# Closing phase of the expert feed-forward timetable, and the semaphore counts that guard the second-layer expert weights

A Trainium2 kernel in raw Bass, reviewed for correctness before it was run.

## The reference

~~~python
import numpy as np
import jax
import jax.numpy as jnp
def _softmax(x, axis=-1):
    return jax.nn.softmax(x, axis=axis)
def _gelu(x):
    return jax.nn.gelu(x, approximate=True)
def _silu(x):
    return jax.nn.silu(x)
def _sigmoid(x):
    return jax.nn.sigmoid(x)
def _layernorm(x, axis=-1, eps=1e-05):
    m = jnp.mean(x, axis=axis, keepdims=True)
    v = jnp.var(x, axis=axis, keepdims=True)
    return (x - m) / jnp.sqrt(v + eps)
def _scatter_add(tgt, idx, src, axis=0):
    return tgt.at[idx].add(src)
def _segment_sum(src, seg, n):
    return jax.ops.segment_sum(src, seg, n)
kernel_name = 'mk_sandwich_d1_jaxref_r4_d6cbc8'
def setup_inputs(seed: int=0):
    np.random.seed(seed)
    _w = jnp.asarray
    def _L0_attn_setup():
        import jax, jax.numpy as jnp
        import numpy as np
        B, T, D, N, R = (2, 512, 256, 16, 64)
        key = jax.random.key(seed)
        ks = jax.random.split(key, 8)
        sc = 0.02
        return {'x': jax.random.normal(ks[0], (B, T, D), jnp.float32), 'W_in': jax.random.normal(ks[1], (2 * D, D), jnp.float32) * sc, 'conv_w': jax.random.normal(ks[2], (D, 3), jnp.float32) * sc, 'W_x': jax.random.normal(ks[3], (R + 2 * N, D), jnp.float32) * sc, 'W_dt': jax.random.normal(ks[4], (D, R), jnp.float32) * sc, 'b_dt': jnp.ones((D,), jnp.float32), 'A_log': jnp.full((D, N), -2.0, jnp.float32), 'D_param': jnp.ones((D,), jnp.float32), 'W_C': jax.random.normal(ks[5], (D, N), jnp.float32) * sc, 'W_out': jax.random.normal(ks[6], (D, D), jnp.float32) * sc}
    _L0_attn_in = _L0_attn_setup()
    def _L0_ffn_setup():
        import jax, jax.numpy as jnp
        import numpy as np
        TOP_K = 2
        key = jax.random.key(seed)
        ks = jax.random.split(key, 6)
        B, S, H, F, E = (4, 512, 256, 1024, 8)
        x = jax.random.normal(ks[0], (B, S, H), dtype=jnp.float32)
        gate_w = jax.random.normal(ks[1], (E, H), dtype=jnp.float32) * 0.02
        W1 = jax.random.normal(ks[2], (E, H, F), dtype=jnp.float32) * (1.0 / np.sqrt(H))
        b1 = jnp.zeros((E, F), dtype=jnp.float32)
        W2 = jax.random.normal(ks[3], (E, F, H), dtype=jnp.float32) * (1.0 / np.sqrt(F))
        b2 = jnp.zeros((E, H), dtype=jnp.float32)
        sW1 = jax.random.normal(ks[4], (H, F), dtype=jnp.float32) * (1.0 / np.sqrt(H))
        sb1 = jnp.zeros((F,), dtype=jnp.float32)
        sW2 = jax.random.normal(ks[5], (F, H), dtype=jnp.float32) * (1.0 / np.sqrt(F))
        sb2 = jnp.zeros((H,), dtype=jnp.float32)
        return {'x': x, 'gate_w': gate_w, 'W1': W1, 'b1': b1, 'W2': W2, 'b2': b2, 'sW1': sW1, 'sb1': sb1, 'sW2': sW2, 'sb2': sb2}
    _L0_ffn_in = _L0_ffn_setup()
    _d = {'L0_attn_x': _L0_attn_in['x'], 'L0_attn_W_in': _L0_attn_in['W_in'], 'L0_attn_conv_w': _L0_attn_in['conv_w'], 'L0_attn_W_x': _L0_attn_in['W_x'], 'L0_attn_W_dt': _L0_attn_in['W_dt'], 'L0_attn_b_dt': _L0_attn_in['b_dt'], 'L0_attn_A_log': _L0_attn_in['A_log'], 'L0_attn_D_param': _L0_attn_in['D_param'], 'L0_attn_W_C': _L0_attn_in['W_C'], 'L0_attn_W_out': _L0_attn_in['W_out'], 'L0_ffn_gate_w': _L0_ffn_in['gate_w'], 'L0_ffn_W1': _L0_ffn_in['W1'], 'L0_ffn_b1': _L0_ffn_in['b1'], 'L0_ffn_W2': _L0_ffn_in['W2'], 'L0_ffn_b2': _L0_ffn_in['b2'], 'L0_ffn_sW1': _L0_ffn_in['sW1'], 'L0_ffn_sb1': _L0_ffn_in['sb1'], 'L0_ffn_sW2': _L0_ffn_in['sW2'], 'L0_ffn_sb2': _L0_ffn_in['sb2']}
    _x0 = _d['L0_attn_x']
    _d['L0_attn_x'] = jax.random.normal(jax.random.fold_in(jax.random.key(seed), 1), (4, 1024, 256), dtype=_x0.dtype)
    del _x0
    return _d
def reference(L0_attn_x, L0_attn_W_in, L0_attn_conv_w, L0_attn_W_x, L0_attn_W_dt, L0_attn_b_dt, L0_attn_A_log, L0_attn_D_param, L0_attn_W_C, L0_attn_W_out, L0_ffn_gate_w, L0_ffn_W1, L0_ffn_b1, L0_ffn_W2, L0_ffn_b2, L0_ffn_sW1, L0_ffn_sb1, L0_ffn_sW2, L0_ffn_sb2):
    def _L0_attn_ref(x, W_in, conv_w, W_x, W_dt, b_dt, A_log, D_param, W_C, W_out):
        import jax, jax.numpy as jnp
        import numpy as np
        B, T, D, N, R = (2, 512, 256, 16, 64)
        xz = jnp.einsum('btd,ed->bte', x, W_in)
        xc, z = jnp.split(xz, 2, axis=-1)
        xp = jnp.pad(xc, ((0, 0), (1, 1), (0, 0)))
        xconv = xp[:, :-2] * conv_w[:, 0] + xp[:, 1:-1] * conv_w[:, 1] + xp[:, 2:] * conv_w[:, 2]
        xs = jax.nn.silu(xconv)
        x_dbl = jnp.einsum('btd,ed->bte', xs, W_x)
        dt_param = x_dbl[..., :R]
        Bp = x_dbl[..., R:R + N]
        Cp = x_dbl[..., R + N:]
        dt = jax.nn.softplus(dt_param @ W_dt.T + b_dt) + 1e-05
        A_disc = jnp.exp(-jnp.exp(A_log)[None, None] * dt[..., None])
        Bx = Bp[:, :, None, :] * dt[..., None] * xs[..., None]
        C = Cp @ W_C.T
        def step(s, inp):
            A_t, Bx_t = inp
            s = A_t * s + Bx_t
            return (s, s.sum(-1))
        s0 = jnp.zeros((x.shape[0], D, N), x.dtype)
        _, ssum = jax.lax.scan(step, s0, (A_disc.transpose(1, 0, 2, 3), Bx.transpose(1, 0, 2, 3)))
        ssum = ssum.transpose(1, 0, 2)
        y = C * ssum + D_param * xs
        return jnp.einsum('btd,ed->bte', y, W_out) * jax.nn.silu(z)
    def _L0_ffn_ref(x, gate_w, W1, b1, W2, b2, sW1, sb1, sW2, sb2):
        import jax, jax.numpy as jnp
        import numpy as np
        TOP_K = 2
        B, S, H = x.shape
        E = gate_w.shape[0]
        x_flat = x.reshape(-1, H)
        logits = x_flat @ gate_w.T
        probs = jax.nn.softmax(logits.astype(jnp.float32), axis=-1)
        top_w, sel = jax.lax.top_k(probs, TOP_K)
        top_w = top_w / jnp.sum(top_w, axis=-1, keepdims=True)
        combine = jnp.sum(jax.nn.one_hot(sel, E, dtype=top_w.dtype) * top_w[..., None], axis=1)
        combine = combine.astype(x.dtype)
        h = jax.nn.gelu(jnp.einsum('th,ehf->tef', x_flat, W1) + b1[None], approximate=False)
        y = jnp.einsum('tef,efh->teh', h, W2) + b2[None]
        out = jnp.einsum('teh,te->th', y, combine)
        sh = jax.nn.gelu(x_flat @ sW1 + sb1, approximate=False)
        out = out + sh @ sW2 + sb2
        return out.reshape(B, S, H)
    x = L0_attn_x
    x = x + _layernorm(_L0_attn_ref(_layernorm(x, axis=-1), L0_attn_W_in, L0_attn_conv_w, L0_attn_W_x, L0_attn_W_dt, L0_attn_b_dt, L0_attn_A_log, L0_attn_D_param, L0_attn_W_C, L0_attn_W_out), axis=-1)
    x = x + _layernorm(_L0_ffn_ref(_layernorm(x, axis=-1), L0_ffn_gate_w, L0_ffn_W1, L0_ffn_b1, L0_ffn_W2, L0_ffn_b2, L0_ffn_sW1, L0_ffn_sb1, L0_ffn_sW2, L0_ffn_sb2), axis=-1)
    return x
_drawn_inputs = setup_inputs
def setup_inputs(seed=0):
    import zlib
    import numpy as np
    out = dict(_drawn_inputs(seed))
    spreads = {'L0_attn_b_dt': (1.0, 0.6),
     'L0_attn_A_log': (-2.0, 0.6),
     'L0_attn_D_param': (1.0, 0.2),
     'L0_ffn_b1': (0.0, 0.1),
     'L0_ffn_b2': (0.0, 0.1),
     'L0_ffn_sb1': (0.0, 0.1),
     'L0_ffn_sb2': (0.0, 0.1)}
    factors = {'L0_attn_W_x': 50.436, 'L0_attn_W_dt': 64.0, 'L0_attn_W_C': 47.309}
    for name, (base, spread) in spreads.items():
        noise = np.random.default_rng([zlib.crc32(name.encode()), seed]).standard_normal(out[name].shape)
        drawn = base * np.exp(spread * noise) if base else spread * noise
        out[name] = jnp.asarray(drawn.astype(out[name].dtype))
    for name, factor in factors.items():
        out[name] = (out[name] * factor).astype(out[name].dtype)
    return out
~~~

## The kernel before

This version failed with a data race:

~~~text
RaceCondition: Single-core race (core 0)
READ(w20_152) without proper synchronization with prior op WRITE(w20_152) that updates got_w20 to 48, but this READ only waited on got_w20 >= 32. The prior op is SDMA packets on HWDGE queue of SP (qSPDynamicHW) engines 0,1,2,3,4,5,6,7,8,9,10,11,12,13,14,15 (#71 on engine 0).
Prior Instruction I-12477 :  SP DMACopy out=[dt.float32@w20_152_set:[[2048, 128], [256, 8], [1, 256]], R64[SP_bcreg0_lo:SP_bcreg0_hi]] in=[dt.float32@W2_set:R[SP_tmp_12475][[256, 128], [32768, 8], [1, 256]], R64[SP_bcreg0_lo:SP_bcreg0_hi]] queue=qSPDynamicHW mode=Copy oob_is_err=True cce_op=AluOpType.bypass single_packet=False ant_dge_precooked=True  update:S[got_w20]+=16
Current Instruction I-948 :  PE Matmult wait:S[got_w20]>=32 out=[dt.float32@psum_set+3072:[[4096, 128], [1, 256]]] in=[dt.float32@w20_152_set:[[2048, 128], [1, 256]], dt.float32@hT1_134_set:[[2048, 128], [1, 128]]] start_tensor_calc=True stop_tensor_calc=False tile_size=(128, 128) tile_position=(0, 0) 
~~~

Parts that the change does not touch are left out, as marked.

~~~python
import itertools
from contextlib import ExitStack
import concourse.bass as bass
from concourse import mybir
T, D, F, E, NB, TB = 4096, 256, 1024, 8, 4, 1024
NC, TC = 8, 512
NTOK = T // 128
QUOTA = [0] + [-(-(2 * TC * (i + 1) - E * 127) // 128) for i in range(1, NC)]
QUOTA = [0] + [QUOTA[i] - QUOTA[i - 1] for i in range(1, NC)]
NHALF = (2 * T + E * 127) // 128
NHALF += NHALF % 2
QUOTA[NC - 1] = NHALF - sum(QUOTA[:NC - 1])
LISTED = [sum(QUOTA[:i + 1]) for i in range(NC)]
NDUO = NHALF // 2
LROWS = E * (T // 128) + 32
CI, CT, CO, CM8, CBASE, CFIRST, CIOTA, CMH, CEP = 0, 128, 256, 384, 392, 400, 408, 432, 440
CW = 441
AHEAD = 4
NA, NS = 5, 5
NG, NID, NW, NV = 4, 12, 3, 2
FIRST_POST, LAST_POST, FIRST_PREP, LAST_PREP = 1, 17, 4, 29
LATE = 6
WAITING = 6
NGEN, NALL = 5, 8
def timetable():
# ... lines 26 to 42 left out
    def room(n):
        while len(open_uses) > room_for[0] - n:
            yield
    def normalised(kind, i, split):
# ... lines 47 to 103 left out
    def main(i):
# ... lines 105 to 107 left out
        for k in range(32):
            if k + AHEAD < 32:
                say("decay", i, k + AHEAD)
            if k % 2 == 0 and k < 30:
                say("spread", i, k // 2 + 1)
            if k % 2 == 0:
# ... lines 114 to 116 left out
    def post(i):
# ... lines 118 to 144 left out
        posted.add(i)
        if i < LATE:
            waiting_s.extend([("s", i, 0), ("s", i, 1)])
        yield
    def route(i):
# ... lines 150 to 166 left out
        yield
    waiting_s, duos = [], [0]
    fetched = {"rows": 0, "w1": 0, "w2": 0}
    ready_at, turned, upped, downed = {}, [0], [0], [0]
    def fetch():
        while fetched["rows"] < min(listed[0], 2 * turned[0] + NG):
# ... lines 173 to 176 left out
            fetched["rows"] += 1
        while fetched["w1"] < min(listed[0], 2 * upped[0] + NW):
            h = fetched["w1"]
            say("fetch1", h)
            ready_at[h] = max(ready_at.get(h, 0), now[0] + WAITING)
            fetched["w1"] += 1
        while fetched["w2"] < min(listed[0], 2 * downed[0] + NV):
            say("fetch2", fetched["w2"])
            fetched["w2"] += 1
    def pick():
        fetch()
        m = duos[0]
        duo = (m < NDUO and fetched["rows"] >= 2 * m + 2 and fetched["w1"] >= 2 * m + 2
               and now[0] >= ready_at[2 * m + 1])
        after_duo = bool(groups) and groups[-1][0] == "d"
        if waiting_s and (not duo or len(waiting_s) >= 4 or (after_duo and not direct[0])):
            groups.append(waiting_s.pop(0))
        elif duo:
            duos[0] += 1
            groups.append(("d", m))
        elif m == NDUO and late_s:
            groups.append(late_s.pop(0))
        else:
            return None
        return len(groups) - 1
    late_s = [("s", i, q) for i in range(LATE, NC) for q in range(2)]
    def down(n):
        yield from room(2)
        g = next(use)
        for part in range(4):
            say("down", n, part, g)
            yield
        say("down_out", n, g)
        if groups[n][0] == "d":
            downed[0] += 1
            later(1, "scatter", n)
        elif groups[n][1] < LATE:
            later(1, "store", n)
        fetch()
    def feed_forward():
        behind, n = None, None
        while True:
            if n is None:
                n = pick()
                if n is None:
# ... lines 222 to 224 left out
                    else:
                        if not late_s and duos[0] == NDUO and not waiting_s:
                            return
                        yield
# ... lines 229 to 251 left out
            turn = None
            if coming is not None and groups[coming][0] == "d":
                yield from room(2)
                turn = (groups[coming][1], next(use))
                say("turn", *turn)
                yield
                say("turn_out", *turn)
                turned[0] += 1
                fetch()
            if behind is not None:
                yield from down(behind)
            behind, n = n, coming
    def part(side, n):
        for _ in range(n):
            next(side, None)
    def length(gen):
        n = sum(1 for _ in gen)
        rows.clear()
        posted.clear()
        open_uses.clear()
        waiting_s.clear()
        return n
    n_prep, n_post = length(prep(1)), length(post(1))
    use = itertools.count()
    beside = feed_forward()
    routing = (step for i in range(NC) for step in route(i))
    for _ in prep(0):
        pass
    for i in range(NC):
        ahead = prep(i + 1) if i + 1 < NC else iter(())
        behind = post(i - 1) if i else iter(())
        done_post = done_prep = 0
        for k, _ in enumerate(main(i)):
            tick()
            if k >= FIRST_POST:
                want = min(n_post, -(-n_post * (k + 1 - FIRST_POST) // (LAST_POST + 1 - FIRST_POST)))
                part(behind, want - done_post)
                done_post = max(want, done_post)
            if k >= FIRST_PREP:
                want = min(n_prep, -(-n_prep * (k + 1 - FIRST_PREP) // (LAST_PREP + 1 - FIRST_PREP)))
                part(ahead, want - done_prep)
                done_prep = max(want, done_prep)
            part(routing, 1)
            if i:
                part(beside, 1 if i < 3 else 1 + k % 2)
        part(behind, 99)
        part(ahead, 99)
    for _ in post(NC - 1):
        tick()
        part(beside, 2)
    direct[0], room_for[0] = True, NALL
    say("widen")
    while listed[0] < NHALF:
        next(routing)
        tick()
        part(beside, 1)
    for n, _ in enumerate(beside):
        tick()
        if late_s and n % 8 == 4 and n // 8 < NC:
            say("load_s", n // 8)
        if duos[0] == NDUO and len(late_s) < 4:
            break
    while agenda:
        tick()
    say("load_z")
    final = finishing(say)
    for n, _ in enumerate(beside):
        tick()
        if 6 <= n < 6 + (NC - LATE) + 2 * LATE:
            part(final, 1)
    for _ in final:
        pass
    return rows, groups
def finishing(say):
    for i in range(LATE, NC):
        say("premix", i)
        yield
    order = list(range(NC))
    for n, i in enumerate(order):
        if i < LATE:
            say("mix", i)
        say("stats", 4, i)
        yield
        if n:
            say("normal", 4, order[n - 1], False)
        say("scales", 4, i)
        if n:
            say("result", order[n - 1])
        yield
    say("normal", 4, order[-1], True)
    say("result", order[-1])
TAKING = {"xT", "nT", "xc", "z", "dtc", "bp", "dt", "cmat", "wout", "logit", "count", "turn", "up", "down"}
GIVING = {"xT_out", "nT_out", "conv", "z_out", "dtc_out", "split", "dt_sum", "yadd", "gated", "lg_out",
          "place", "turn_out", "up_out", "down_out"}
TOP, WEIGH, PLACE, SELECT = 13, 3, 7, 18
def used(step, a):
    return a[2] if step == "up_out" else a[-1]
def emptied(step, a):
    i, n = (*a, 0, 0)[:2]
    if step in ("xT", "nT", "z"):
        return step + "_out", 2 * i + n + 1
    if step == "xc":
        return "conv", 6 * i + 3 * n + 3
    if step == "dtc":
        return "dtc_out", i + 1
    if step == "bp":
        return "split", 4 * i + 4
    if step == "dt":
        return "dt_done", 2 * i + n + 1
    if step == "cmat":
        return "yadd", 2 * i + n + 1
    if step == "wout":
        return "gated", 2 * i + n + 1
    if step == "logit":
        return "lg_out", i + 1
    if step == "count":
        return "place", PLACE * (i + 1)
    if step == "turn":
        return "turn_out", i + 1
    if step == "up":
        return "up_out", 4 * i + n + 1
    if step == "down" and n == 3:
        return "down_out", i + 1
def banks():
    where, turns, before, held, last, at, size = {}, {}, {}, set(), {}, -1, NGEN
    for step, *a in PLAN:
        if step == "widen":
            size = NALL
        elif step in TAKING and a[-1] not in where:
            g = a[-1]
            assert len(held) < size
            at = (at + 1) % size
            while at in held:
# ... lines 385 to 394 left out
PLAN, GROUPS = timetable()
EMPTIED = {row[-1]: e for row in PLAN if (e := emptied(row[0], row[1:]))}
BANK, TURN, BEFORE = banks()
NTH = {group: n for n, group in enumerate(GROUPS)}
DOWN = {row[1]: row[3] for row in PLAN if row[0] == "down"}
TURNED = {row[1]: row[2] for row in PLAN if row[0] == "turn"}
APART = sum(row[0] == "gelu" for row in PLAN)
assert all(row[1] < APART for row in PLAN if row[0] == "gelu")
def stored():
    value, slot = {}, {(kind, k): 0 for kind in "sd" for k in range(3)}
    for n, group in enumerate(GROUPS):
        slot[group[0], n % 3] += 32 if group[0] == "d" else 16 if group[1] < LATE else 0
        value[n] = slot[group[0], n % 3]
    return value
STORED = stored()
def act_tiles(split):
    return (0, 2) if split else range(4)
def build(nc, x, W_inT, conv_w, W_xT, W_dtT, b_dt, A_log, D_param, W_CT, W_outT, gate_wT,
          W1, b1, W2, b2, sW1, sb1, sW2, sb2, cst, sel, vals, out):
    f32, bf16, i32, u32 = mybir.dt.float32, mybir.dt.bfloat16, mybir.dt.int32, mybir.dt.uint32
    ALU, ACT, AX = mybir.AluOpType, mybir.ActivationFunctionType, mybir.AxisListType
    x1_d = nc.dram_tensor("x1_d", [T, D], f32, kind="Internal").ap()
    xn_d = nc.dram_tensor("xn_d", [T, D], f32, kind="Internal").ap()
    sh_d = nc.dram_tensor("sh_d", [T, D], f32, kind="Internal").ap()
    z_d = nc.dram_tensor("z_d", [2 * T, D], f32, kind="Internal").ap()
    list_d = nc.dram_tensor("list_d", [LROWS * 128, 2], i32, kind="Internal").ap()
    lists = list_d.rearrange("(r p) w -> p r w", p=128)
    with ExitStack() as ctx:
# ... lines 423 to 430 left out
        def sem(name):
            return ctx.enter_context(nc.semaphore(name))
        def rows8(a):
            return a.rearrange("(j p) d -> p j d", p=128)
        C = put("C", [128, CW])
        SEL = put("SEL", [96, 16], bf16)
# ... lines 437 to 440 left out
        VAL = put("VAL", [128, 64, 2], i32)
# ... lines 442 to 459 left out
        ID = [put(f"ID{i}", [128, 2], i32) for i in range(NID)]
        pr, oh1, oh2, eq, pos = (put(f"r{i}", [128, 4, 8]) for i in range(5))
        M = put("M", [128, 5, 8])
# ... lines 463 to 477 left out
        G = [put(f"G{i}", [128, 256]) for i in range(NG)]
        XT = [put(f"XT{i}", [128, 2, 2, 128]) for i in range(2)]
        bb1 = [put(f"bb1{i}", [128, 8]) for i in range(NW)]
        bb2 = [put(f"bb2{i}", [128, D]) for i in range(NV)]
        weights = at[0]
        w1 = [put(f"w1{i}", [128, 2, F]) for i in range(NW)]
        w2 = [put(f"w2{i}", [128, 8, D]) for i in range(NV)]
        kept = at[0]
        PADS = put("PADS", [128, LROWS, 2], i32)
# ... lines 487 to 496 left out
        A = [put(f"A{i}", [128, 512]) for i in range(NA)]
        S0 = [[put(f"Ssum{i}{c}", [128, 512]) for c in range(2)] for i in range(2)]
        S = [put(f"S{i}", [128, 512]) for i in range(NS)]
# ... lines 500 to 507 left out
        SS = [put(f"SS{n}", [128, 2, 256]) for n in range(2 * LATE)]
        Z = [[put(f"Z{n}{k}", [128, 2, 256]) for k in range(2)] for n in range((roof - at[0]) // 4096)]
        at[0] = weights
        Z += [[put(f"Z{n}{k}", [128, 2, 256]) for k in range(2)] for n in range(len(Z), 16)]
        assert at[0] <= kept
        PSUM = ctx.enter_context(nc.psum_tensor("psum", [128, 8 * 512], f32))
        PS = [PSUM[:, 512 * i:512 * i + 512] for i in range(8)]
        BB, UB = PS[0:2], PS[2]
# ... lines 516 to 543 left out
        got_g = [sem(f"got_g{i}") for i in range(NG)]
        got_w1 = [sem(f"got_w1{i}") for i in range(NW)]
        got_w2 = [sem(f"got_w2{i}") for i in range(NV)]
        turn_out = sem("turn_out")
        st_y, st_sh = ([sem(f"stored_{k}{i}") for i in range(3)] for k in "ys")
# ... lines 549 to 568 left out
        def _(eng):
# ... lines 570 to 574 left out
            for step, *a in PLAN:
# ... lines 576 to 691 left out
                        t = eng.matmul(ps[:, 8 * j + 8:40], ones, M[:, j:j + 1, :].to_broadcast([128, 4 - j, 8]),
                                       start=False, stop=j == 3)
                    t.then_inc(full[BANK[g]], 1)
                elif step == "turn":
                    m, g = a
                    ps = take(g)
                    for k in range(2):
                        h = 2 * m + k
                        eng.wait_ge(got_g[h % NG], 16 * (h // NG + 1))
                        for c in range(2):
                            t = eng.transpose(ps[:, 256 * k + 128 * c:256 * k + 128 * c + 128],
                                              G[h % NG][:, 128 * c:128 * c + 128], ident)
                    t.then_inc(full[BANK[g]], 1)
                elif step == "up":
                    n, u, g = a
                    kind, *what = GROUPS[n]
                    ps = take(g)
                    if kind == "s":
                        i, q = what
                        if n == 0:
                            eng.wait_ge(got_s, 64)
                        for f in range(2):
                            for k in range(2):
                                t = eng.matmul(ps[:, 256 * f:256 * f + 256],
                                               s1[:, k, 128 * (2 * u + f):128 * (2 * u + f) + 128],
                                               nT[i % 3][:, k, 256 * q:256 * q + 256], start=k == 0, stop=k == 1)
                    else:
                        m, = what
                        h, f0 = 2 * m + u // 2, 4 * (u % 2)
                        if u == 0:
                            eng.wait_ge(turn_out, m + 1)
                        if u % 2 == 0:
                            eng.wait_ge(got_w1[h % NW], 32 * (h // NW + 1))
                        for f in range(4):
                            for k in range(2):
                                t = eng.matmul(ps[:, 128 * f:128 * f + 128],
                                               w1[h % NW][:, k, 128 * (f0 + f):128 * (f0 + f) + 128],
                                               XT[m % 2][:, u // 2, k, :], start=k == 0, stop=k == 1)
                    t.then_inc(full[BANK[g]], 1)
                elif step == "down":
                    n, part, g = a
                    kind, *what = GROUPS[n]
                    k = part // 2
                    if part == 0:
                        take(g)
                        if n < APART:
                            eng.wait_ge(gelu, n + 1)
                        else:
                            eng.wait_ge(up_out, 4 * n + 4)
                    if kind == "s":
                        w = s2
                    else:
                        h = 2 * what[0] + k
                        w = w2[h % NV]
                        if part % 2 == 0:
                            eng.wait_ge(got_w2[h % NV], 32 * (h // NW + 1))
                    for f in range(4 * (part % 2), 4 * (part % 2) + 4):
                        t = eng.matmul(bank(g)[:, 256 * k:256 * k + 256], hT[n % 2][:, f, 128 * k:128 * k + 128],
                                       w[:, f, :], start=f == 0, stop=f == 7)
                    if part == 3:
                        t.then_inc(full[BANK[g]], 1)
        @block.vector
        def _(eng):
            def into(kind, i, j):
                if kind == 4:
                    return Z[2 * i + j // 2][0][:, j % 2, :]
                return {1: xnb, 2: gb, 3: nb}[kind][:, j, :]
            def of(kind, i, j):
                if kind == 4:
                    return Z[2 * i + j // 2][0][:, j % 2, :]
                return {1: xnb, 2: gb, 3: gb}[kind][:, j, :]
            def scales(kind, i):
                eng.wait_ge(rstd[kind], i + 1)
                if i >= 2:
                    eng.wait_ge(norma[kind], act_normals(kind, i - 2))
                eng.scalar_tensor_tensor(nm[kind][i % 2], mv[kind][:, :, 0], -1.0, rs[kind][i % 2],
                                         ALU.mult, ALU.mult).then_inc(nmd[kind], 1)
            def apply(kind, i):
                eng.wait_ge(nmd[kind], i + 1)
                for j in (1, 3):
                    eng.tensor_scalar(into(kind, i, j), of(kind, i, j), rs[kind][i % 2][:, j:j + 1],
                                      nm[kind][i % 2][:, j:j + 1], ALU.mult, ALU.add).then_inc(normv[kind], 1)
            done = {}
            def one(s, i):
                i.then_inc(s, 1)
                done[s] = done.get(s, 0) + 1
                eng.wait_ge(s, done[s])
            def over_e(v):
                return v.unsqueeze(2).to_broadcast([128, 4, 8])
            def over_j(v, n=4):
                return v.unsqueeze(1).to_broadcast([128, n, 8])
            def best(score, m, oh):
                one(top, eng.reduce_max(m, score, axis=AX.X))
                one(top, eng.tensor_tensor(eq, score, over_e(m), ALU.is_equal))
                one(top, eng.tensor_tensor(eq, eq, over_j(iom8), ALU.mult))
                one(top, eng.tensor_reduce(ix, eq, axis=AX.X, op=ALU.min))
                one(top, eng.tensor_tensor(oh, over_e(ix), over_j(iom8), ALU.is_equal))
            eng.wait_ge(got_c, 48)
            for step, *a in PLAN:
                if step == "stats":
                    kind, b = a
                    n = 4
                    if kind == 1 and b == 0:
                        eng.wait_ge(got_hx, 64)
                        eng.bn_stats(stats[4][0:8, 0, :], hx[0:8, :]).then_inc(edge_mv, 1)
                        eng.wait_ge(edge_mv, 1)
                        eng.bn_aggr(mv[4][0:8, 0, :], stats[4][0:8, 0, :]).then_inc(edge_mv, 1)
                        eng.wait_ge(edge_mv, 2)
                        eng.tensor_scalar(rs[4][0][0:8, 0:1], mv[4][0:8, 0, 1:2], eps[0:8], None,
                                          ALU.add).then_inc(edge_mv, 1)
                    for j in range(n):
                        if kind == 1 and j % 2 == 0:
                            eng.wait_ge(got_x[j // 2], 16 * (b + 1))
                        elif kind == 2 and j == 0:
                            eng.wait_ge(gated, 2 * b + 2)
                        elif kind == 3 and j % 2 == 0:
                            if b == NC - 1:
                                eng.wait_ge(x1v, j // 2 + 1)
                            else:
                                eng.wait_ge(x1p, 2 * b + j // 2 + 1)
                        elif kind == 4 and j % 2 == 0:
                            if b < LATE:
                                eng.wait_ge(mix, 2 * (2 * b + j // 2) + 2)
                            else:
# ... lines 816 to 827 left out
                elif step == "normal":
                    kind, b, both = a
                    if kind == 1 and b == 0:
                        eng.wait_ge(edge_mv, 4)
                        eng.scalar_tensor_tensor(nm[4][0][0:8, 0:1], mv[4][0:8, 0, 0:1], -1.0, rs[4][0][0:8, 0:1],
# ... lines 833 to 846 left out
                elif step == "conv":
                    i, c, g = a
                    p, ps = xs[i % 2][:, c, :], bank(g)
                    if c == 0 and i >= 2:
                        eng.wait_ge(u_done, 2 * (i - 1))
                    eng.wait_ge(full[BANK[g]], TURN[g])
# ... lines 853 to 876 left out
                elif step == "mult":
# ... lines 878 to 881 left out
                    for c in range(2):
                        if n == 0:
                            eng.wait_ge(u_done, 2 * i + c + 1)
                        if m and c == 0:
                            eng.wait_ge(scan, 2 * m - 1)
                        eng.tensor_tensor(bb if c else UB, us[i % 2][:, c, :], bb, ALU.mult).then_inc(mult, 1)
# ... lines 888 to 963 left out
                                                 bank(g)[:, 0:32].rearrange("p (j e) -> p j e", j=4), ALU.add))
                    one(place, eng.tensor_tensor(oh1, oh1, pos, ALU.mult))
                    one(place, eng.tensor_tensor(oh2, oh2, pos, ALU.mult))
                    one(place, eng.reduce_sum(posf[:, 0:4], oh1, axis=AX.X))
                    one(place, eng.reduce_sum(posf[:, 4:8], oh2, axis=AX.X))
                    one(place, eng.tensor_copy(posi[:, 8 * i:8 * i + 8], posf))
                    one(place, eng.tensor_tensor(filled, filled, bank(g)[:, 32:40], ALU.add))
                    assert done[place] == PLACE * (i + 1)
                elif step == "select":
                    i, = a
                    q, sl, end = QUOTA[i], slice(LISTED[i] - QUOTA[i], LISTED[i]), i == NC - 1
                    one(select, eng.tensor_scalar(fi, filled, 127.0 if end else 0.0, None, ALU.add))
                    one(select, eng.tensor_scalar(fi, fi, 7, None, ALU.logical_shift_right))
                    one(select, eng.tensor_copy(ff_, fi))
                    one(select, eng.tensor_tensor(av, ff_, begun, ALU.subtract))
                    one(select, eng.tensor_tensor_scan(te, ones[:, 0:8], av, 0.0, ALU.mult, ALU.add))
                    one(select, eng.tensor_tensor(ts, te, av, ALU.subtract))
                    one(select, eng.tensor_tensor(vv, begun, ts, ALU.subtract))
                    one(select, eng.tensor_tensor(dv[:, 0:7], vv[:, 1:8], vv[:, 0:7], ALU.subtract))
                    one(select, eng.tensor_scalar(dv[:, 7:8], vv[:, 7:8], -1.0, float(E * T // 128), ALU.mult, ALU.add))
                    one(select, eng.tensor_tensor(ge[:, 0:q, :], iota[:, 0:q].unsqueeze(2).to_broadcast([128, q, 8]),
                                                  over_j(te, q), ALU.is_ge))
                    one(select, eng.reduce_sum(ef[:, 0:q], ge[:, 0:q, :], axis=AX.X))
                    one(select, eng.tensor_scalar(texp[:, sl], ef[:, 0:q], 7.0, None, ALU.min))
                    one(select, eng.tensor_tensor(ge[:, 0:q, :], ge[:, 0:q, :], over_j(dv, q), ALU.mult))
                    one(select, eng.reduce_sum(ad[:, 0:q], ge[:, 0:q, :], axis=AX.X))
                    one(select, eng.scalar_tensor_tensor(trow[:, sl], ad[:, 0:q], vv[:, 0:1], iota[:, 0:q], ALU.add, ALU.add))
                    one(select, eng.tensor_scalar(xx, ts, -1.0, float(q), ALU.mult, ALU.add))
                    one(select, eng.scalar_tensor_tensor(xx, xx, 0.0, av, ALU.max, ALU.min))
                    one(select, eng.tensor_tensor(begun, begun, xx, ALU.add))
                    assert done[select] == SELECT * i
                elif step == "turn_out":
                    m, g = a
                    eng.wait_ge(full[BANK[g]], TURN[g])
                    if m >= 2:
                        eng.wait_ge(up_out, 4 * NTH["d", m - 2] + 4)
                    eng.tensor_copy(XT[m % 2].rearrange("p k c t -> p (k c t)"), bank(g)).then_inc(turn_out, 1)
                elif step == "down_out":
                    n, g = a
                    kind, *what = GROUPS[n]
                    eng.wait_ge(full[BANK[g]], TURN[g])
                    if n == 0:
                        eng.wait_ge(got_s, 64)
                    if kind == "s" and what[0] >= LATE:
                        i, q = what
                        eng.wait_ge(premix, 4 * (i - LATE) + 2 * q + 2)
                        to = Z[2 * i + q][0]
                        eng.tensor_tensor(to.rearrange("p j d -> p (j d)"), to.rearrange("p j d -> p (j d)"), bank(g),
                                          ALU.add).then_inc(down_out, 1)
                    else:
                        wait_stored(eng, n - 3)
                        for k in range(2):
                            bias = sb2t
                            if kind == "d":
                                h = 2 * what[0] + k
                                eng.wait_ge(got_w2[h % NV], 32 * (h // NW + 1))
                                bias = bb2[h % NV]
                            t = eng.tensor_tensor(y[n % 3][:, k, :], bias, bank(g)[:, 256 * k:256 * k + 256], ALU.add)
                        t.then_inc(down_out, 1)
                elif step == "premix":
                    i, = a
                    eng.wait_ge(weigh, WEIGH * NC)
                    for n in (2 * i, 2 * i + 1):
                        eng.wait_ge(got_z[n], 32)
                        for k in range(2):
                            for j in range(2):
                                t = eng.scalar_tensor_tensor(Z[n][0][:, j, :], Z[n][k][:, j, :],
                                                             wts[:, k, 2 * n + j:2 * n + j + 1],
                                                             Z[n][0][:, j, :] if k else sb2t, ALU.mult, ALU.add)
                            t.then_inc(premix, 1)
                            eng.wait_ge(premix, 4 * (i - LATE) + 2 * (n - 2 * i) + k + 1)
                elif step == "mix":
                    i, = a
                    for n in (2 * i, 2 * i + 1):
                        eng.wait_ge(got_z[n], 32)
                        eng.wait_ge(got_l[i], 64)
                        if n == 0:
                            eng.wait_ge(weigh, WEIGH * NC)
                        for k in range(2):
                            for j in range(2):
                                t = eng.scalar_tensor_tensor(SS[n][:, j, :] if k == 0 else Z[n][0][:, j, :],
                                                             Z[n][k][:, j, :], wts[:, k, 2 * n + j:2 * n + j + 1],
                                                             SS[n][:, j, :], ALU.mult, ALU.add)
                            t.then_inc(mix, 1)
                            eng.wait_ge(mix, 2 * n + k + 1)
                elif step == "result":
                    i, = a
                    for q in range(2):
                        n = 2 * i + q
                        if i == NC - 1:
                            eng.wait_ge(norma[4], act_normals(4, i - 1) + q + 1)
                            eng.wait_ge(normv[4], q + 1)
                        else:
                            eng.wait_ge(norma[4], 4 * i + 2 * q + 2)
                        eng.wait_ge(got_l[i], 64 if i < LATE else 32)
                        eng.tensor_tensor(X1[n], X1[n], Z[n][0], ALU.add).then_inc(resd, 1)
        @block.scalar
        def _(eng):
            def exp_ln():
                eng.preload_act_table_set("natural_log_exp_and_others")
            def evacuate(g):
                eng.wait_ge(full[BANK[g]], TURN[g])
                return bank(g)
            exp_ln()
            eng.wait_ge(got_v, 128)
            eng.activation(nea, nea, ACT.Exp).then_inc(nea_exp, 1)
            for step, *a in PLAN:
                if step == "normal":
                    kind, b, both = a
                    eng.wait_ge(nmd[kind], b + 1)
                    if kind == 3 and b:
                        eng.wait_ge(st_xn, 16 * b)
                        eng.wait_ge(nT_out, 2 * b)
# ... lines 1077 to 1083 left out
                elif step == "xT_out":
# ... lines 1085 to 1088 left out
                    ps = evacuate(g)
                    if i and c == 0:
                        eng.wait_ge(z_out, 2 * i)
                        eng.wait_ge(conv, 6 * i)
                    eng.copy(xnT[:, c, :], ps).then_inc(xT_out, 1)
                elif step == "z_out":
                    i, q, g = a
                    ps = evacuate(g)
                    if i >= 2 and q == 0:
                        eng.wait_ge(gated, 2 * (i - 1))
                    eng.copy(zs[i % 2][:, 2 * q:2 * q + 2, :], ps.rearrange("p (j d) -> p j d", j=2)).then_inc(z_out, 1)
# ... lines 1100 to 1127 left out
                elif step == "dt_out":
                    i, c, g = a
                    ps = evacuate(g)
                    if c == 0 and i >= 2:
                        eng.wait_ge(u_done, 2 * (i - 1))
                    eng.activation(dts[i % 2][:, c, :], ps, ACT.Relu, bias=bdt[:, c:c + 1]).then_inc(dt_out, 1)
# ... lines 1134 to 1153 left out
                elif step == "nT_out":
                    i, c, g = a
                    ps = evacuate(g)
                    if i >= 3 and c == 0:
                        eng.wait_ge(up_out, 4 * NTH["s", i - 3, 1] + 4)
                        eng.wait_ge(lg_out, i - 2)
# ... lines 1160 to 1168 left out
                elif step == "up_out":
# ... lines 1170 to 1172 left out
                    ps = evacuate(g)
                    if n >= 2 and u == 0:
                        eng.wait_ge(full[BANK[DOWN[n - 2]]], TURN[DOWN[n - 2]])
                    if kind == "s":
                        if n == 0 and u == 0:
                            eng.wait_ge(got_s, 64)
                        for f in range(2):
                            t = eng.activation(hT[n % 2][:, 2 * u + f, :], ps[:, 256 * f:256 * f + 256], fn,
                                               bias=sb1t[:, 2 * u + f:2 * u + f + 1])
                    else:
                        k, f0 = u // 2, 4 * (u % 2)
                        h = 2 * what[0] + k
                        eng.wait_ge(got_w1[h % NW], 32 * (h // NW + 1))
                        for f in range(4):
                            t = eng.activation(hT[n % 2][:, f0 + f, 128 * k:128 * k + 128], ps[:, 128 * f:128 * f + 128],
                                               fn, bias=bb1[h % NW][:, f0 + f:f0 + f + 1])
                    t.then_inc(up_out, 1)
                elif step == "gelu":
# ... lines 1191 to 1195 left out
        def _(eng):
# ... lines 1197 to 1200 left out
            for step, *a in PLAN:
                if step == "stats":
                    kind, b = a
                    n = 4
                    if kind == 1 and b == 0:
                        eng.wait_ge(edge_mv, 3)
                        eng.tensor_tensor(rs[4][0][0:8, 0:1], rs[4][0][0:8, 0:1], mhalf[0:8, 0:1],
                                          ALU.pow).then_inc(edge_mv, 1)
                    eng.wait_ge(statd[kind], 3 * b + 3)
                    eng.tensor_tensor(rs[kind][b % 2][:, 0:n], rs[kind][b % 2][:, 0:n], mhalf[:, 0:n],
                                      ALU.pow).then_inc(rstd[kind], 1)
                    if kind == 1 and b == 0:
                        eng.wait_ge(nea_exp, 1)
                        eng.tensor_scalar(nea, nea, -1.0, None, ALU.mult).then_inc(nea_neg, 1)
# ... lines 1215 to 1277 left out
        def _(eng):
# ... lines 1279 to 1310 left out
            for step, *a in PLAN:
# ... lines 1312 to 1351 left out
                elif step == "fetch1":
                    h, = a
                    if h >= NW:
                        eng.wait_ge(up_out, 4 * NTH["d", (h - NW) // 2] + 2 * ((h - NW) % 2) + 2)
                    eng.wait_ge(select, SELECT * chunk_of(h))
                    e = eng.value_load(texp[0:1, h:h + 1], min_val=0, max_val=E - 1)
                    eng.dma_start(w1[h % NW], w1v[bass.ds(e, 1)].squeeze(0)).then_inc(got_w1[h % NW], 16)
                    eng.dma_start(bb1[h % NW], b1[bass.ds(e, 1)].squeeze(0)).then_inc(got_w1[h % NW], 16)
                elif step == "fetch2":
                    h, = a
                    if h >= NV:
                        eng.wait_ge(down_out, NTH["d", (h - NV) // 2] + 1)
                    eng.wait_ge(select, SELECT * chunk_of(h))
                    e = eng.value_load(texp[0:1, h:h + 1], min_val=0, max_val=E - 1)
                    eng.dma_start(w2[h % NV], w2v[bass.ds(e, 1)].squeeze(0)).then_inc(got_w2[h % NV], 16)
                    eng.dma_start(bb2[h % NV], b2[bass.ds(e, 1)].to_broadcast([128, D])).then_inc(got_w2[h % NV], 16)
                elif step == "load_s":
                    i, = a
# ... lines 1370 to 1373 left out
                    for q in range(2):
                        n = 2 * i + q
                        if i < LATE:
                            wait_stored(eng, NTH["s", i, q])
                            eng.dma_start(SS[n], rows8(sh_d[256 * n:256 * n + 256, :])).then_inc(got_l[i], 16)
                        eng.dma_start(X1[n], rows8(x1_d[256 * n:256 * n + 256, :])).then_inc(got_l[i], 16)
                elif step == "load_z":
                    for m in range(NDUO - 3, NDUO):
                        wait_stored(eng, NTH["d", m])
                    for n in [*range(2 * LATE, 16), *range(2 * LATE)]:
                        for k in range(2):
                            r0 = T * k + 256 * n
# ... lines 1386 to 1394 left out
def kernel(**inputs):
# ... lines 1396 to 1435 left out
    aps = {n: nc.dram_tensor(n, v.shape, mb.dt.from_np(v.dtype), kind="ExternalInput").ap()
           for n, v in arrays.items()}
    out = nc.dram_tensor("out", (NB, TB, D), mb.dt.float32, kind="ExternalOutput").ap()
# ... lines 1439 to 1442 left out
~~~

## The change

The second-layer expert weights rotate through `NV` = 2 buffers, so the waits of the matmul and of the bias add are now computed from `NV`. The closing phase loads the scattered expert rows only after the last expert pair has gone through its down projection and its scatter has been issued. The two late chunks are then premixed straight away, so that the four remaining shared-expert groups can add onto them. The weighted mix and the final normalisation of the other chunks are spread over the steps of those groups.

~~~diff
--- before.py
+++ after.py
@@ -308,17 +308,18 @@
     for n, _ in enumerate(beside):
         tick()
         if late_s and n % 8 == 4 and n // 8 < NC:
             say("load_s", n // 8)
-        if duos[0] == NDUO and len(late_s) < 4:
+        if downed[0] == NDUO:
             break
     while agenda:
         tick()
     say("load_z")
     final = finishing(say)
+    part(final, NC - LATE)
     for n, _ in enumerate(beside):
         tick()
-        if 6 <= n < 6 + (NC - LATE) + 2 * LATE:
+        if 6 <= n < 6 + 2 * LATE:
             part(final, 1)
     for _ in final:
         pass
     return rows, groups
@@ -743,9 +744,9 @@
                     else:
                         h = 2 * what[0] + k
                         w = w2[h % NV]
                         if part % 2 == 0:
-                            eng.wait_ge(got_w2[h % NV], 32 * (h // NW + 1))
+                            eng.wait_ge(got_w2[h % NV], 32 * (h // NV + 1))
                     for f in range(4 * (part % 2), 4 * (part % 2) + 4):
                         t = eng.matmul(bank(g)[:, 256 * k:256 * k + 256], hT[n % 2][:, f, 128 * k:128 * k + 128],
                                        w[:, f, :], start=f == 0, stop=f == 7)
                     if part == 3:
@@ -1015,9 +1016,9 @@
                         for k in range(2):
                             bias = sb2t
                             if kind == "d":
                                 h = 2 * what[0] + k
-                                eng.wait_ge(got_w2[h % NV], 32 * (h // NW + 1))
+                                eng.wait_ge(got_w2[h % NV], 32 * (h // NV + 1))
                                 bias = bb2[h % NV]
                             t = eng.tensor_tensor(y[n % 3][:, k, :], bias, bank(g)[:, 256 * k:256 * k + 256], ALU.add)
                         t.then_inc(down_out, 1)
                 elif step == "premix":
~~~

## The check

The check is the build for the chip, then a run in the instruction-level simulator with its race detector on. The run must end, and the outputs must be finite and agree with the reference within bounds. The ways it can end:

A. it passes
B. a data race: two accesses to the same memory (SBUF, PSUM or DRAM) that nothing orders, a PSUM bank conflict among them
C. a semaphore race: a wait that different increments can meet, or an increment or clear that is not ordered with a wait and can change what the wait sees
D. deadlock or hang: instructions wait on each other for ever, whether the build finds the cycle, the simulator stops, or the run times out
E. NaN or inf turns up in an output or on the way
F. wrong values: finite, but they differ from the reference by more than the check allows
G. a read of memory that was never written or still holds another tile's data, or an access out of bounds
H. the build refuses the kernel: no space, an operand or instruction that the hardware rules do not allow, or a check of the builder such as low-precision accumulation
I. the chip stops the program with an error

## The review, before the run

**Second-layer weights.** `fetch2` issues two DMAs per half, `w2` and `bb2`. Each adds 16 to `got_w2[h % NV]`, so the use numbered h // 2 of a slot ends at 32·(h // 2 + 1).
- For h = 2 the old wait was 32·(2 // 3 + 1) = 32, which is the reported race. The new wait is 64, and h = 71 waits for 32·36 = 1152.
- PE in `down` and DVE in `down_out` both use the new count.
- Refill waits for `down_out` of pair (h − 2) // 2. DVE reaches that increment only after `full` from the last matmul and its own read of `bb2`, so neither buffer is overwritten early.
- No other place indexes these slots with `NW`. The `got_w1` waits correctly keep `NW` = 3.

**Order of the plan at the end.** NHALF is 72 and NDUO is 36. Halves 70 and 71 are fetched only once `downed` is 35.
- The old break came when the first late group was picked, with `downed` at 35. `load_z` then preceded `down_out` of pair 35 in the plan while waiting for pair 35's scatter.
- The new break needs `downed[0] == NDUO`. All `fetch2` steps are then in the plan, and `while agenda: tick()` leaves no scatter to come after `load_z`.
- Every visible wait in this region now points to an earlier step of the plan.

**`load_z` over the weight memory.** Part of `Z` lies on `w1` and `w2`. The chain is PE `up`, ACT `up_out`, PE `down`, DVE `down_out`, scatter, `wait_stored`, SP.
- Pairs 33 to 35 should be consecutive groups, because the early `s` groups are used up well before. They therefore cover all three `n % 3` semaphores, and the cumulative counts cover every scatter.
- All 72 halves of `w1` are consumed by then.

**Premix.** `part(final, NC - LATE)` takes exactly two yields, chunks 6 and 7.
- At the break, group (6,0) has not been downed, so both premixes precede its `down_out`.
- `down_out` waits for 4·(i − 6) + 2q + 2, which is the k = 1 increment of that half.
- `got_z[n] >= 32` matches two DMAs. DVE blocks here on SP, which needs only work already issued.

**Mix and finish.** The window of 2·LATE = 12 steps covers mix, stats and scales for chunks 0 to 5. Roughly 27 late-group steps remain, and the trailing loop drains whatever is left.
- `stats` for chunks 6 and 7 falls after all late `down_out` steps.
- `rs[4]` and `nm[4]` alternate between two copies. `result` waits on `norma` before chunk i + 2 overwrites them.

**`load_s`.** All eight are needed, the last at step 60. QUOTA[7] = 23, so about twelve pairs remain at some nine steps each, over 100 steps. `late_s` is still non-empty when the new break comes. `got_l` counts of 64 and 32 match the DMAs issued.

**Other checks, safe.**
- `nT[i % 3]` for chunks 6 and 7 has no later writer.
- Late groups skip `y`, and `stored()` adds 0 for them.
- In `down`, the k = 0 columns are finished before k = 1 starts. The Trainium skill's PSUM page says a first matmul clears the bank's written-bits and not its data, so the first half survives.
- The late sum `sb2` + w0·z0 + w1·z1 + shared output has the right layout and n = 2i + q.

**Least trust.** The late loads are written over scan-phase memory (`SS`, `X1`, the first `Z` tiles). The waits at the head of `load_s` and the tail of `load_z` are not shown. The earlier run stopped at the second expert pair, so it never exercised this overlay, the widened bank pool or the late groups. A missing wait there would appear as a race. A dependency placed late in the plan would appear as a hang.

Chances: A 63%, B 14%, C 2%, D 9%, E 2%, F 5%, G 3%, H 1%, I 1%.

Forecast: A

## The result

The version passed the check. It also gave the right result on a Trainium2 chip.

## Why

**Second-layer weights.** The earlier run names the fault. PE read the slot-0 tile `w20_152` after waiting for `got_w20 >= 32`, while the DMA that refills it raises the count to 48.
- The number fits half 2: `32 * (h // NW + 1)` with `NW` = 3 gives 32, and half 2 is the second use of slot 0 because `NV` = 2.
- `fetch2` adds 16 for `w2` and 16 for `bb2`, so each use adds 32. The new `32 * (h // NV + 1)` gives 64 for half 2 and 1152 for half 71, the full total each time.
- `down` and `down_out` both carry the new count.
- A wait for 48 would be too weak as well. The Trainium skill's DMA page says that transfers sharing a semaphore can fill the count between them, and only the full total shows that all has landed.

In the other direction, `fetch2` waits for `eng.wait_ge(down_out, NTH["d", (h - NV) // 2] + 1)`. That step's `full` wait covers PE's reads of `w2`, and the step itself reads `bb2`.

**`load_z` against the last fetches.** The race message puts the `w2` DMA on SP, and `fetch2` and `load_z` belong to one engine's loop.
- `fetch` emits halves 70 and 71 only when `2 * downed[0] + NV` reaches 72, so after `down` of pair 34.
- With `downed[0] == NDUO` all `fetch2` steps precede `load_z` in the plan. `while agenda: tick()` leaves no scatter to come after it either.
- Under the old condition the break fell when the first late group was picked, before `down` of pair 35. `load_z` then came before that `down` in the plan and waited for pair 35's scatter. Under the old count PE's wait for half 70 was 32 * (70 // 3 + 1) = 768, which the slot's earlier fills already meet, so PE would not have waited for that fetch. The old closing order was not reached, since the race stopped the earlier version.

**Premix before `down_out`.** Both run on DVE, and `down_out` of a late group waits for `premix`.
- `down` yields after each of its four parts before `say("down_out", n, g)`. `downed[0]` becomes 36 inside `down` of pair 35, so the break falls before `down_out` of (6,0).
- `part(final, NC - LATE)` then takes exactly the two premix yields.
- A premix placed after that `down_out` would leave DVE waiting for its own later step. This was not run.

**The window.** `2 * LATE` = 12 yields cover mix, stats and scales of chunks 0 to 5. Had the old length of 14 stayed beside the new `part`, `stats` of chunk 6 would have been issued at step 18 of the loop. The step generator's omitted lines decide whether that still comes after the late `down_out` steps.

**The overlay.** The `Z` tiles that do not fit below `roof` are placed from `weights` on, where `w1` and then `w2` lie. `load_z` waits for the stores of the last three pairs, and each store follows the `down_out` that follows PE's reads.

**`load_s`.** `result` waits for `got_l[i]` at 64 or 32. A chunk whose load was never emitted would stop DVE for ever, so the ended run shows that all eight were emitted.

**What the evidence leaves open.** The two count fixes and the new closing order arrived together, so no run separates them. The pass shows that whatever waits stand in the omitted lines of `load_s` and `load_z` drew no race report for this plan, but not which of them is needed. The old break with the new counts was not run.

## On a chip

A simulator pass alone leaves open whether the chip's own DMA and engine timing meets the same order; here a Trainium2 run also gave the right result, as the result states. Correct output on a chip does not prove the order for every timing: the Trainium skill's DMA page reports an unordered pair of packets on one queue where the second read stale data in most trials when it directly followed the first, and in none with five or more packets between them, and it calls that no guarantee.

## The review in hindsight

The review's forecast was right. The step that decided it was recounting `got_w2` by use of the slot, 32·(h // 2 + 1), and checking it at halves 2 and 71 in both readers. The second was placing halves 70 and 71 against `load_z` in the SP order.

Two steps were asserted where printed lines could carry more. "At the break, group (6,0) has not been downed" is true, but the reason is that `down` yields four times before `say("down_out", n, g)`, which the review does not say. "Pairs 33 to 35 should be consecutive groups" stayed a supposition, although the claim that `load_z` covers every scatter rests on it; the run's pass supports the waits but does not show the group order.

The least-trusted place, the overlay and its waits, was sensibly chosen: the earlier run had not reached it.

## What to carry to other kernels

When buffers rotate with one semaphore per buffer, compute each wait on these semaphores from the depth of that ring, and test the formula at the first reuse and at the last use. Where several DMAs share one semaphore, wait for the total of all of them, and check that no later transfer can add to that semaphore while they are in flight. When a step that waits for late work moves in a static plan, check that nothing this work needs stands behind that step, or behind anything that waits for that step, in any engine's order.
